# A change to a kernel

A Trainium2 kernel in raw Bass. Each change is traced through the code before it is run; then its result is given, and at the end why.

## The reference

~~~python
import numpy as np
import jax
import jax.numpy as jnp
def _softmax(x, axis=-1):
    return jax.nn.softmax(x, axis=axis)
def _gelu(x):
    return jax.nn.gelu(x, approximate=True)
def _silu(x):
    return jax.nn.silu(x)
def _sigmoid(x):
    return jax.nn.sigmoid(x)
def _layernorm(x, axis=-1, eps=1e-05):
    m = jnp.mean(x, axis=axis, keepdims=True)
    v = jnp.var(x, axis=axis, keepdims=True)
    return (x - m) / jnp.sqrt(v + eps)
def _scatter_add(tgt, idx, src, axis=0):
    return tgt.at[idx].add(src)
def _segment_sum(src, seg, n):
    return jax.ops.segment_sum(src, seg, n)
kernel_name = 'mk_gnn_ffn_d1_gnn_r8_7a2eb6'
def setup_inputs(seed: int=0):
    np.random.seed(seed)
    _w = jnp.asarray
    def _rec_inputs():
        import jax
        import jax.numpy as jnp
        _gk = jax.random.key(seed)
        x = -0.0002117 + 1 * jax.random.normal(jax.random.fold_in(_gk, 1), (1250, 1024), jnp.float32)
        src = jax.random.randint(jax.random.fold_in(_gk, 2), (40000,), 0, 1250, jnp.int32)
        dst = jnp.minimum((1250 * jax.random.uniform(jax.random.fold_in(_gk, 3), (40000,)) ** 2.0).astype(jnp.int32), 9999)
        _o = jnp.argsort(dst, stable=True)
        src = src[_o]
        dst = dst[_o]
        return (x, src, dst)
    x, src, dst = _rec_inputs()
    def _L0_gnn_setup():
        import jax, jax.numpy as jnp
        import numpy as np
        N_NODES = 3125
        N_EDGES = 50000
        D = 1024
        def _sage_layer(h, edge_src, edge_dst, deg_inv, W_self, W_neigh, b):
            msg = h[edge_src]
            agg = jax.ops.segment_sum(msg, edge_dst, num_segments=h.shape[0])
            mean = agg * deg_inv[:, None]
            return h @ W_self + mean @ W_neigh + b
        key = jax.random.key(seed)
        ks = jax.random.split(key, 8)
        s = 1.0 / np.sqrt(D)
        return {'x': jax.random.normal(ks[0], (N_NODES, D), dtype=jnp.float32), 'edge_src': jax.random.randint(ks[1], (N_EDGES,), 0, N_NODES, dtype=jnp.int32), 'edge_dst': jax.random.randint(ks[2], (N_EDGES,), 0, N_NODES, dtype=jnp.int32), 'W_self0': jax.random.normal(ks[3], (D, D), dtype=jnp.float32) * s, 'W_neigh0': jax.random.normal(ks[4], (D, D), dtype=jnp.float32) * s, 'b0': jnp.zeros((D,), dtype=jnp.float32), 'W_self1': jax.random.normal(ks[5], (D, D), dtype=jnp.float32) * s, 'W_neigh1': jax.random.normal(ks[6], (D, D), dtype=jnp.float32) * s, 'b1': jnp.zeros((D,), dtype=jnp.float32)}
    _L0_gnn_all = _L0_gnn_setup()
    _L0_gnn_in = {k: v for k, v in _L0_gnn_all.items() if k in ('W_self0', 'W_neigh0', 'b0', 'W_self1', 'W_neigh1', 'b1')}
    del _L0_gnn_all
    def _L0_ffn_setup():
        import jax, jax.numpy as jnp
        import numpy as np
        B, F, D, H, E, K = (4, 256, 1024, 256, 8, 2)
        key = jax.random.key(seed)
        ks = jax.random.split(key, 9)
        sc = lambda k, shape, fan_in: jax.random.normal(k, shape, jnp.float32) * fan_in ** (-0.5)
        return {'x': jax.random.normal(ks[0], (B, F, D), jnp.float32), 'rw1': sc(ks[1], (D, D), D), 'rb1': jnp.zeros((D,), jnp.float32), 'rw2': sc(ks[2], (D, E), D), 'rb2': jnp.zeros((E,), jnp.float32), 'ew1': sc(ks[3], (E, D, H), D), 'eb1': jnp.zeros((E, H), jnp.float32), 'ew2': sc(ks[4], (E, H, D), H), 'eb2': jnp.zeros((E, D), jnp.float32)}
    _L0_ffn_all = _L0_ffn_setup()
    _L0_ffn_in = {k: v for k, v in _L0_ffn_all.items() if k in ('rw1', 'rb1', 'rw2', 'rb2', 'ew1', 'eb1', 'ew2', 'eb2')}
    del _L0_ffn_all
    return {'x': x, 'src': src, 'dst': dst, 'L0_gnn_W_self0': _L0_gnn_in['W_self0'], 'L0_gnn_W_neigh0': _L0_gnn_in['W_neigh0'], 'L0_gnn_b0': _L0_gnn_in['b0'], 'L0_gnn_W_self1': _L0_gnn_in['W_self1'], 'L0_gnn_W_neigh1': _L0_gnn_in['W_neigh1'], 'L0_gnn_b1': _L0_gnn_in['b1'], 'L0_ffn_rw1': _L0_ffn_in['rw1'], 'L0_ffn_rb1': _L0_ffn_in['rb1'], 'L0_ffn_rw2': _L0_ffn_in['rw2'], 'L0_ffn_rb2': _L0_ffn_in['rb2'], 'L0_ffn_ew1': _L0_ffn_in['ew1'], 'L0_ffn_eb1': _L0_ffn_in['eb1'], 'L0_ffn_ew2': _L0_ffn_in['ew2'], 'L0_ffn_eb2': _L0_ffn_in['eb2']}
def reference(x, src, dst, L0_gnn_W_self0, L0_gnn_W_neigh0, L0_gnn_b0, L0_gnn_W_self1, L0_gnn_W_neigh1, L0_gnn_b1, L0_ffn_rw1, L0_ffn_rb1, L0_ffn_rw2, L0_ffn_rb2, L0_ffn_ew1, L0_ffn_eb1, L0_ffn_ew2, L0_ffn_eb2):
    import jax
    import jax.numpy as jnp
    def _L0_gnn_ref(x, edge_src, edge_dst, W_self0, W_neigh0, b0, W_self1, W_neigh1, b1):
        import jax, jax.numpy as jnp
        import numpy as np
        N_NODES = 3125
        N_EDGES = 50000
        D = 1024
        def _sage_layer(h, edge_src, edge_dst, deg_inv, W_self, W_neigh, b):
            msg = h[edge_src]
            agg = jax.ops.segment_sum(msg, edge_dst, num_segments=h.shape[0])
            mean = agg * deg_inv[:, None]
            return h @ W_self + mean @ W_neigh + b
        N = x.shape[0]
        deg = jax.ops.segment_sum(jnp.ones_like(edge_dst, dtype=x.dtype), edge_dst, num_segments=N)
        deg_inv = 1.0 / jnp.maximum(deg, 1.0)
        h = jax.nn.relu(_sage_layer(x, edge_src, edge_dst, deg_inv, W_self0, W_neigh0, b0))
        out = _sage_layer(h, edge_src, edge_dst, deg_inv, W_self1, W_neigh1, b1)
        return out
    def _L0_ffn_ref(x, rw1, rb1, rw2, rb2, ew1, eb1, ew2, eb2):
        import jax, jax.numpy as jnp
        import numpy as np
        B, F, D, H, E, K = (4, 256, 1024, 256, 8, 2)
        b, f, d = x.shape
        t = x.reshape(b * f, d)
        logits = jax.nn.silu(t @ rw1 + rb1) @ rw2 + rb2
        vals, idx = jax.lax.top_k(logits, K)
        rows = jnp.arange(t.shape[0])[:, None]
        masked = jnp.full_like(logits, -jnp.inf).at[rows, idx].set(vals)
        w = jax.nn.softmax(masked, axis=1)
        eh = jax.nn.silu(jnp.einsum('td,edh->teh', t, ew1) + eb1[None])
        eo = jnp.einsum('teh,ehd->ted', eh, ew2) + eb2[None]
        y = t + jnp.einsum('te,ted->td', w, eo)
        return y.reshape(b, f, d)
    x = x + _L0_gnn_ref(_layernorm(x, axis=-1), src, dst, L0_gnn_W_self0, L0_gnn_W_neigh0, L0_gnn_b0, L0_gnn_W_self1, L0_gnn_W_neigh1, L0_gnn_b1)
    x = x + _L0_ffn_ref(_layernorm(x, axis=-1)[None], L0_ffn_rw1, L0_ffn_rb1, L0_ffn_rw2, L0_ffn_rb2, L0_ffn_ew1, L0_ffn_eb1, L0_ffn_ew2, L0_ffn_eb2)[0]
    return x
_drawn_inputs = setup_inputs
def setup_inputs(seed=0):
    import zlib
    import numpy as np
    out = dict(_drawn_inputs(seed))
    spreads = {'L0_gnn_b0': (0.0, 0.1),
     'L0_gnn_b1': (0.0, 0.1),
     'L0_ffn_rb1': (0.0, 0.1),
     'L0_ffn_rb2': (0.0, 0.1),
     'L0_ffn_eb1': (0.0, 0.422),
     'L0_ffn_eb2': (0.0, 0.1)}
    factors = {}
    for name, (base, spread) in spreads.items():
        noise = np.random.default_rng([zlib.crc32(name.encode()), seed]).standard_normal(out[name].shape)
        drawn = base * np.exp(spread * noise) if base else spread * noise
        out[name] = jnp.asarray(drawn.astype(out[name].dtype))
    for name, factor in factors.items():
        out[name] = (out[name] * factor).astype(out[name].dtype)
    return out
~~~

## The kernel

This version passes the check below. Parts that the changes do not touch are left out, as marked.

~~~python
from contextlib import ExitStack
import concourse.bass as bass
from concourse import mybir
F32 = mybir.dt.float32
F32R = mybir.dt.float32r
BF16 = mybir.dt.bfloat16
F16 = mybir.dt.float16
I32 = mybir.dt.int32
U16 = mybir.dt.uint16
ALU = mybir.AluOpType
ACT = mybir.ActivationFunctionType
AX = mybir.AxisListType
ds = bass.ds
N = 1250
D = 1024
P = 125
NT = N // P
# ... lines 18 to 22 left out
NW = N // W
# ... lines 24 to 41 left out
NX = 8
HID = 256
AHEAD = 4
TOP = 2
M = 256
NS = (TOP * N + NX * (M - 1)) // M
SUB = M // 128
# ... lines 49 to 62 left out
def build(nc, I, out):
    ctx = ExitStack()
    with ctx:
# ... lines 66 to 100 left out
        h_hi = H("h_hi", [128, KT, N], F32R)
        h_lo = H("h_lo", [128, KT, N], F32R)
        adj = Region(R_A)("adj", [P, NT, N], F32R)
# ... lines 104 to 138 left out
        L = Region(R_ACC)
        xn = L("xn", [P, 2, D], F32)
        xin = L("xin", [P, AHEAD, D], F32)
        L = Region(R_SLAB)
# ... lines 143 to 145 left out
        L = Region(R_WORK)
        yT = L("yT", [128, N], F32)
        self_part = L("self_part", [128, N], F32)
        dinv_row = L("dinv_row", [128, N], F32)
        y_hi = L("y_hi", [P, NT, 128], F32R)
        y_lo = L("y_lo", [P, NT, 128], F32R)
        L = Region(R_ACC)
        layer_out = L("layer_out", [128, N], F32)
        L = Region(R_ACC)
        yT0 = L("yT0", [128, N], F32)
        self0 = L("self0", [128, N], F32)
        y_hi0 = L("y_hi0", [P, NT, 128], F32R)
        y_lo0 = L("y_lo0", [P, NT, 128], F32R)
        L = Region(R_H)
        h1 = L("h1", [128, KT, N], F32)
# ... lines 161 to 164 left out
        for name, at in zip(("wn", "ws"), n1_at):
            L = Region(at)
# ... lines 167 to 170 left out
        L = Region(n1_at[0] + 8 * KT * TW)
        b1t = L("b1t", [P, TW], F32)
        assert L.at <= R_A
        L = Region(R_ACC)
# ... lines 175 to 177 left out
        L = Region(R_WORK)
# ... lines 179 to 184 left out
        L = Region(n1_at[1])
# ... lines 186 to 190 left out
        for u, at in enumerate(rw_at):
            L = Region(at)
# ... lines 193 to 196 left out
        L = Region(R_A)
        hidden = L("hidden", [128, 2, N], F32)
        base = L("base", [P, 2, D], F32)
        hd_hi = L("hd_hi", [128, 2, N], F32R)
        hd_lo = L("hd_lo", [128, 2, N], F32R)
        lg16 = L("lg16", [2 * NX, N], F32)
# ... lines 203 to 206 left out
        ids_i = S("ids_i", [128, NS * SUB], I32)
        to_i = S("to_i", [128, NS * SUB], I32)
        padi = S("padi", [128, NS * SUB], I32)
        padf = S("padf", [128, NS * SUB], F32)
        tok_of = S("tok_of", [128, NS * SUB], F32)
        slot_w = S("slot_w", [128, NS * SUB], F32)
        step_x = S("step_x", [1, NS], I32)
        w3 = S("w3", [P, 3, TOP * NT], BF16)
        parts3 = S("parts3", [128, 3 * NS * SUB], F32)
        S = Region(R_ACC + 33824)
        toki = S("toki", [P, TOP, NT, 2], I32)
        tok16 = S("tok16", [P, TOP, NT, 2], F16)
# ... lines 219 to 222 left out
        stepi = S("stepi", [1, NS], I32)
        stepm = S("stepm", [1, NS], F32)
        before = S("before", [P, P], F32)
# ... lines 226 to 232 left out
        peak = S("peak", [P, TOP, NT], F32)
# ... lines 234 to 236 left out
        sel = S("sel", [P, TOP, NT, NX], BF16)
# ... lines 238 to 244 left out
        chosen = S("chosen", [P, TOP, NT, NX], F32)
        slotf = S("slotf", [P, TOP, NT], F32)
        weight = S("weight", [P, TOP, NT], F32)
        share = S("share", [P, NT], F32)
        block_ = S("block_", [P, TOP, NT], F32)
        block2 = S("block2", [P, TOP * NT, 2], F16)
        slot2 = S("slot2", [P, TOP * NT, 2], F16)
        step_past = S("step_past", [1, NS, NX - 1], F32)
        step_f = S("step_f", [1, NS], F32)
        block_hot = S("block_hot", [P, TOP * NT, NS * SUB], F16)
        block_tok = S("block_tok", [P, TOP * NT, NS * SUB], F16)
        place_hot = S("place_hot", [P, TOP * NT, 128], F16)
        assert S.at <= R_WORK
        S = Region(R_WORK + 8800)
        place_b = S("place_b", [P, TOP * NT, 128], BF16)
        block_w = S("block_w", [P, TOP * NT, 3, NS * SUB], BF16)
# ... lines 261 to 268 left out
        x_rows = S("x_rows", [128, 2, SUB, D], F32)
# ... lines 270 to 277 left out
        o_rows = S("o_rows", [128, 2, SUB, D], F32)
        assert S.at <= R_CONST
        ps = ctx.enter_context(nc.psum_tensor("ps", [128, 8, 512], F32))
        y_d = nc.dram_tensor("y_d", (KT, 2, P, NT, 128), F32, kind="Internal").ap()
        self_d = nc.dram_tensor("self_d", (KT, 128, N), F32, kind="Internal").ap()
        x2_d = nc.dram_tensor("x2_d", (N, D), F32, kind="Internal").ap()
        t_d = nc.dram_tensor("t_d", (N, D), F32, kind="Internal").ap()
# ... lines 285 to 289 left out
        def wait_apart(e, sem, value):
            e.wait_ge(sem, value)
            e.sem_inc(s_none, 1)
        @on("gpsimd")
        def _(e):
# ... lines 295 to 297 left out
            e.affine_select(out=ident[:], in_=ident[:], compare_op=ALU.not_equal, fill=1.0, base=0,
                            pattern=[[-1, 128]], channel_multiplier=1).then_inc(s_id, 1)
# ... lines 300 to 314 left out
        def _(e):
# ... lines 316 to 321 left out
            e.activation(adj[:].rearrange("p t n -> p (t n)"), zero[0:P, :].to_broadcast([P, NT * N]), ACT.Copy).then_inc(s_az, 1)
        @on("gpsimd")
        def _(e):
            e.memset(d_next[:], 1 << 20).then_inc(s_ones, 1)
            e.iota(seq_i[:], [[1, KW]], base=0, channel_multiplier=0).then_inc(s_iota, 1)
            e.iota(step_i[:], [[1, FAST]], base=0, channel_multiplier=0).then_inc(s_iota, 1)
            e.iota(edge_i[:], [[1, 1]], base=0, channel_multiplier=W).then_inc(s_iota, 1)
# ... lines 329 to 333 left out
            e.affine_select(out=earlier[:], in_=earlier[:], compare_op=ALU.is_gt, fill=0.0, base=0,
                            pattern=[[1, NW]], channel_multiplier=-1).then_inc(s_iota, 1)
            e.affine_select(out=differ[:], in_=ident[0:NW, 0:NW], compare_op=ALU.not_equal, fill=-1.0, base=-1,
                            pattern=[[1, NW]], channel_multiplier=-1).then_inc(s_iota, 1)
        @on("vector")
        def _(e):
# ... lines 340 to 344 left out
            def link(ins):
                n[0] += 1
                ins.then_inc(s_tb, 1)
                e.wait_ge(s_tb, n[0])
            def rounded(out, in_, d):
                link(e.tensor_scalar(out, in_, 1.0 / d, 0.5 / d - 0.5, ALU.mult, ALU.add))
                link(e.tensor_scalar(out, out, ROUND, ROUND, ALU.add, ALU.subtract))
# ... lines 352 to 356 left out
            link(e.tensor_scalar(high, low, float(W), None, ALU.add))
# ... lines 358 to 363 left out
            link(e.tensor_tensor(runs, e0, c0, ALU.subtract))
            link(e.tensor_scalar(runs, runs, 1.0 / G, 0.5 - 0.5 / G, ALU.mult, ALU.add))
            link(e.tensor_scalar(runs, runs, ROUND, ROUND, ALU.add, ALU.subtract))
            e.sem_inc(s_ecast, 1)
# ... lines 368 to 370 left out
            link(e.scalar_tensor_tensor(out=scol[:, 0:NCH], in0=key[:, 0:NCH], scalar=-float(P), in1=scol[:, 0:NCH],
                                        op0=ALU.mult, op1=ALU.add))
            link(e.scalar_tensor_tensor(out=key[:, 0:NCH], in0=key[:, 0:NCH], scalar=float(W), in1=dcol[:],
                                        op0=ALU.mult, op1=ALU.add))
            rounded(part[:], dcol[:], W)
            link(e.scalar_tensor_tensor(out=key[:, 0:NCH], in0=part[:], scalar=float(SPAN - W), in1=key[:, 0:NCH],
                                        op0=ALU.mult, op1=ALU.add))
            e.wait_ge(s_etp, 4)
            link(e.tensor_copy(first_, ps[0:NW, 4, 0:1]))
            link(e.scalar_tensor_tensor(out=o, in0=first_, scalar=-float(G), in1=c0, op0=ALU.mult, op1=ALU.add))
            e.sem_inc(s_ecast, 1)
# ... lines 382 to 384 left out
            link(e.tensor_scalar(past_d[:], past[:], dd, None, ALU.mult))
            e.sem_inc(s_ecast, 1)
# ... lines 387 to 389 left out
            e.sem_inc(s_ecast, 1)
            e.wait_ge(s_etp, 6)
            link(e.tensor_scalar(window[:], ps[0:P, 5, 0:FAST], -float(SPAN), float(SPAN), ALU.mult, ALU.add))
            link(e.tensor_scalar(tabj[:], ps[0:1, 5, 0:FAST], 1.0, None, ALU.subtract))
# ... lines 394 to 396 left out
            link(e.tensor_scalar(col[0:1, 13:14], col[0:1, 14:15], float(NCH), None, ALU.mult))
            link(e.scalar_tensor_tensor(out=junk[0:1, 0:FAST], in0=step_n[0:1, :], scalar=float(G),
                                        in1=ps[0:1, 5, 256:256 + FAST], op0=ALU.mult, op1=ALU.add))
            link(e.tensor_scalar(tabc[:], junk[0:1, 0:FAST], col[0:1, 13:14], float(NCH), ALU.max, ALU.min))
            link(e.memset(col[:, 9:10], 0.0))
            link(e.memset(col[:, 15:16], -float(SPAN)))
# ... lines 403 to 430 left out
        def rest_slab(e, u, done, value):
            e.wait_ge(done, value)
            e.tensor_tensor(w_lo[:, u, :, :], w_raw[:, u, :, :], w_hi[:, u, :, :].bitcast(F32), ALU.subtract).then_inc(done, 1)
# ... lines 434 to 451 left out
        def layer_norm(tag, src, between):
# ... lines 453 to 484 left out
            def _(e):
# ... lines 486 to 492 left out
                def low(i, u):
                    for g in range(2):
                        e.wait_ge(hi, 2 * i + g + 1)
                        e.tensor_tensor(part_of(h_lo, i, g), bank(u, g), part_of(h_hi, i, g).bitcast(F32),
                                        ALU.subtract).then_inc(lo, 1)
                def inverse(i, u):
# ... lines 499 to 501 left out
                    e.scalar_tensor_tensor(out=rstd[:, u, 2:3], in0=mv[:, u, 0:1], scalar=-1.0,
                                           in1=rstd[:, u, 1:2], op0=ALU.mult, op1=ALU.mult).then_inc(st, 1)
# ... lines 504 to 545 left out
        def early(e, lo, i):
            if i == 5:
                e.wait_ge(lo, 8)
                e.wait_ge(l0_wok[0], 2)
                e.sem_inc(l0_zfull, 3)
# ... lines 551 to 561 left out
        class Counts:
# ... lines 563 to 568 left out
            def start(self, e):
                e.sem_inc(self.hot, self.ring)
                e.sem_inc(self.prod, self.ring)
                e.sem_inc(self.took, 2)
            def place(self, e, n, b, c, base):
# ... lines 574 to 576 left out
                e.activation(key_now[:, b, :, :], twice(key), ACT.Identity, bias=base).then_inc(self.now, 1)
# ... lines 578 to 605 left out
        def unsorted(engine):
            @on(engine)
            def _(e):
# ... lines 609 to 613 left out
                base = col[:, 9:10]
                flag = e.value_load(flagi[0:1, 0:1], min_val=0, max_val=1)
                with e.If(flag):
                    with e.Fori(0, NW) as j:
                        n = j * ROUNDS
                        with e.Fori(0, ROUNDS // (2 * PAIR)) as r:
                            for b in range(0, 2 * PAIR, PAIR):
                                at = r * (2 * PAIR) + b
                                for i in range(PAIR):
                                    if engine == "scalar":
                                        any_order.place(e, n + at + i, b + i, (at + i) * G, base)
# ... lines 625 to 630 left out
                        if engine == "scalar":
                            wait_apart(e, any_order.now, n + ROUNDS)
                            e.activation(base, base, ACT.Identity, bias=col[:, 15:16]).then_inc(moved, 1)
# ... lines 634 to 636 left out
                with e.Else():
                    e.sem_inc(s_none, 1)
                if engine == "vector":
                    e.sem_inc(s_any, 1)
# ... lines 641 to 676 left out
        def _(e):
            e.sem_inc(x_free, 3)
            e.sem_inc(own_out, 3)
            e.sem_inc(t_free, 1)
# ... lines 681 to 773 left out
        def _(e):
            def low(m, g):
                e.wait_ge(t_hi, 3 * m + g + 1)
                to, bank = high_group(e, g, y_lo0)
                e.tensor_tensor(to, bank, high_group(e, g, y_hi0)[0].bitcast(F32), ALU.subtract).then_inc(t_free, 1)
# ... lines 779 to 788 left out
            def body(m, last):
                for t in range(SLOTS):
# ... lines 791 to 803 left out
                    if last and t == 10:
                        e.wait_ge(by_order.took, FAST + 2)
                        e.sem_inc(s_acc, 1)
            tiles(e, body)
        @on("sync")
        def _(e):
            e.sem_inc(y_st, 16)
# ... lines 811 to 823 left out
        def _(e):
# ... lines 825 to 828 left out
            with e.Else():
                e.sem_inc(s_deg, 3)
# ... lines 831 to 881 left out
        def third_low(e, v, q):
            w = THIRDS[q][1]
            e.wait_ge(n1_whi, 2 * q + v + 1)
            e.tensor_tensor(n1_lo[v][:, :, 0:w], n1_raw[v][:, :, 0:w], n1_hi[v][:, :, 0:w].bitcast(F32),
                            ALU.subtract).then_inc(n1_wlo, 1)
# ... lines 887 to 899 left out
        def tile_low(e, n, k0=0, k1=KT):
            i, u = n % NT, n % 2
            e.tensor_tensor(hs_lo[:, u, k0:k1, :], h1[:, k0:k1, tile_of(i)], hs_hi[:, u, k0:k1, :].bitcast(F32),
                            ALU.subtract).then_inc(hs_l, 1)
# ... lines 904 to 919 left out
        def _(e):
            e.wait_ge(s_acc, 1)
            e.wait_ge(y_st, 48 * (KT - 1) + 16)
            e.sem_inc(u_done, 3)
# ... lines 924 to 961 left out
        def _(e):
            def total(n, banks, self_, between=lambda c: None):
                for c, (a, w) in enumerate(COLS):
# ... lines 965 to 967 left out
                    e.tensor_tensor(layer_out[:, a:a + w], ps[:, banks[c], 0:w], dinv_row[:, a:a + w], ALU.mult).then_inc(part_done, 1)
# ... lines 969 to 1037 left out
        r_log = sem("r_log")
# ... lines 1039 to 1042 left out
        CHUNKS = 3 * KT
# ... lines 1044 to 1112 left out
        def _(e):
# ... lines 1114 to 1121 left out
            def base_load(j):
# ... lines 1123 to 1126 left out
                by_rows(e, base[:, u, :], x2_d[tile_of(j), :], b_in[u])
            def based(j):
                u = j % 2
                e.wait_ge(b_in[u], 32 * (j // 2) + 32)
                e.tensor_scalar(base[:, u, :], base[:, u, :], rstd2[:, j, 3:4], rstd2[:, j, 2:3],
                                ALU.mult, ALU.add).then_inc(l2_sum, 1)
                e.wait_ge(l2_sum, j + 1)
                by_rows(e, out[tile_of(j), :], base[:, u, :], b_st[u])
# ... lines 1135 to 1145 left out
        def _(e):
# ... lines 1147 to 1221 left out
            def logits(i):
# ... lines 1223 to 1228 left out
                e.matmul(ps[0:NX, 5 + c, 0:w], rwp[:, m, 0:NX], hd_lo[:, u, a:a + w], start=False, stop=(m == KT - 1),
                         skip_group_check=True).then_inc(r_log, 1)
# ... lines 1231 to 1255 left out
            for i in range(3, CHUNKS):
# ... lines 1257 to 1260 left out
            logits(CHUNKS - 2)
            e.wait_ge(r_hid, CHUNKS - 3)
            e.wait_ge(r_hh, CHUNKS + 1)
            turned_logits(0, 3)
            logits(CHUNKS - 1)
            e.wait_ge(r_hh, CHUNKS + 2)
            turned_logits(3, 6)
            e.wait_ge(r_hh, CHUNKS + 3)
            turned_logits(6, NT).then_inc(r_log, 1)
        @on("scalar")
        def _(e):
# ... lines 1272 to 1301 left out
            def hidden_high(i):
# ... lines 1303 to 1306 left out
                if i >= 6:
                    wait_apart(e, r_log, i - 5)
                e.activation(hd_hi[:, u, a:a + w], hidden[:, u, a:a + w], ACT.Copy).then_inc(r_hh, 1)
            def logits_out(c):
                a, w = COLS[c]
                wait_apart(e, r_log, CHUNKS - 2 + c)
# ... lines 1313 to 1354 left out
        def _(e):
# ... lines 1356 to 1359 left out
            def summed(n, cols):
# ... lines 1361 to 1364 left out
                e.scalar_tensor_tensor(out=cols, in0=ps[0:P, 2 + n % 2, 0:w], scalar=dinv_c[:, j:j + 1], in1=s_rows1[:, j, 0:w],
                                       op0=ALU.mult, op1=ALU.add).then_inc(s_agg, 1)
            def inverse(j):
# ... lines 1368 to 1371 left out
                e.scalar_tensor_tensor(out=rstd2[:, j, 2:3], in0=mv[:, u, 0:1], scalar=-1.0,
                                       in1=rstd2[:, j, 1:2], op0=ALU.mult, op1=ALU.mult).then_inc(l2_v, 1)
            def low(j, gs=range(2)):
                for g in gs:
                    e.wait_ge(hi, 2 * j + g + 1)
                    e.tensor_tensor(turned_part(h_lo, j, g), turn_bank(j % 2, g), turned_part(h_hi, j, g).bitcast(F32),
                                    ALU.subtract).then_inc(lo, 1)
            def slab_low_r(m):
                u = m % 2
                e.wait_ge(r_whi, m + 1)
                e.tensor_tensor(rw_lo[u][:], rw_raw[u][:], rw_hi[u][:].bitcast(F32), ALU.subtract).then_inc(r_wlo, 1)
            def hidden_low(i):
# ... lines 1384 to 1387 left out
                e.tensor_tensor(hd_lo[:, u, a:a + w], hidden[:, u, a:a + w], hd_hi[:, u, a:a + w].bitcast(F32),
                                ALU.subtract).then_inc(r_hl, 1)
            e.wait_ge(s_dc, 2)
            for q in range(NQ):
                w = THIRDS[q][1]
                for i in range(NT):
                    n = NT * q + i
                    e.wait_ge(z_h, n + 1)
                    e.tensor_tensor(z_lo[:, i, 0:w], ps[0:P, n % 2, 0:w], z_hi[:, i, 0:w].bitcast(F32),
                                    ALU.subtract).then_inc(z_l, 1)
                    e.wait_ge(sn_full, n + 1)
                    e.wait_ge(s_x, 3 * q + group_of(i) + 1)
                    e.tensor_tensor(s_rows1[:, i, 0:w], ps[0:P, 2 + n % 2, 0:w], s_rows1[:, i, 0:w], ALU.add).then_inc(s_own, 1)
                    if n + 2 < NT * NQ:
                        e.wait_ge(hs_h, n + 5)
                        tile_low(e, n + 2)
                for j in range(NT):
                    n = NT * q + j
                    if q < NQ - 1:
                        summed(n, s_rows1[:, j, 0:w])
                        moments(n, s_rows1[:, j, 0:w])
                        if j == 5:
                            third_low(e, 0, q + 1)
                        if j == NT - 2:
                            third_low(e, 1, q + 1)
                        continue
                    if used(j):
                        e.wait_ge(x3_st[SLOT[j]], 32 * used(j))
                    cols = rowbuf[SLOT[j]][:, LATER:D]
                    summed(n, cols)
                    moments(n, cols)
                    e.wait_ge(s_mom, n + 1)
                    e.bn_aggr(mv[:, j % 2, :], stats2[:, j, :, :].rearrange("p a b -> p (a b)")).then_inc(l2_v, 1)
                    if j >= 2:
                        low(j - 2, [0])
                    inverse(j)
                    if j >= 2:
                        low(j - 2, [1])
                    if j == 4:
                        slab_low_r(0)
                        e.wait_ge(r_pair, 1)
                        e.tensor_tensor(rwp[:, :, NX:2 * NX], rw2[:], rwp[:, :, 0:NX].bitcast(F32), ALU.subtract).then_inc(r_pair, 1)
            low(NT - 2)
            low(NT - 1)
            hidden_low(0)
            e.tensor_scalar(rstd2[:, :, 3:4], rstd2[:, :, 1:2], 1.0, None, ALU.add).then_inc(l2_v, 1)
            e.wait_ge(l2_v, 3 * NT + 1)
            for m in range(KT):
                if m > 0:
                    hidden_low(3 * m)
                if m + 1 < KT:
                    slab_low_r(m + 1)
                hidden_low(3 * m + 1)
                hidden_low(3 * m + 2)
            e.wait_ge(r_log, CHUNKS + 1)
        def base_stored(e):
            for u in range(2):
                e.wait_ge(b_st[u], 32 * (NT // 2))
        g_c = sem("g_c")
        g_v = sem("g_v")
        g_ls = sem("g_ls")
        g_act = sem("g_act")
        g_dve = sem("g_dve")
        g_pe = sem("g_pe")
        g_x = sem("g_x")
        g_ok = sem("g_ok")
        g_eb = sem("g_eb")
        g_to = sem("g_to")
        g_sl = sem("g_sl")
        NB_ = NS * SUB
        ALLC = TOP * NT
        @on("sync")
        def _(e):
            e.dma_start(rb2b[:], I["L0_ffn_rb2"].partition_broadcast(P)).then_inc(g_eb, 16)
            e.dma_start(eb1c[:], I["L0_ffn_eb1"].rearrange("e (k p) -> p (e k)", p=128),
                        allow_slow_non_contiguous=True).then_inc(g_eb, 16)
        @on("gpsimd")
        def _(e):
            for u in range(2):
                e.wait_ge(t_st[u], 32 * (NT // 2))
            e.wait_ge(tp, 2 * NT)
# ... lines 1469 to 1477 stand in the diff
            e.affine_select(out=belowm[:], in_=belowm[:], compare_op=ALU.is_gt, fill=0.0, base=0,
                            pattern=[[1, NX], [-1, NX]], channel_multiplier=0).then_inc(g_c, 1)
            e.affine_select(out=before[:], in_=before[:], compare_op=ALU.is_gt, fill=0.0, base=0,
                            pattern=[[1, P]], channel_multiplier=-1).then_inc(g_c, 1)
            e.tensor_copy(tok16[:], toki[:]).then_inc(g_c, 1)
            e.tensor_copy(seqh[:], seqi[:]).then_inc(g_c, 1)
            e.tensor_copy(padf[:], padi[:]).then_inc(g_c, 1)
            e.tensor_copy(code[:], codei[:]).then_inc(g_c, 1)
            e.tensor_copy(stepm[:], stepi[:]).then_inc(g_c, 1)
            e.wait_ge(g_c, 15)
            e.tensor_copy(before_b[:], before[:]).then_inc(g_c, 1)
            e.memset(same[:], 0.0).then_inc(g_c, 1)
            for t in range(NT):
                e.wait_ge(g_c, 17 + t)
                e.affine_select(out=same[:], in_=same[:], compare_op=ALU.not_equal, fill=1.0, base=-NX * t,
                                pattern=[[-1, NX]], channel_multiplier=1).then_inc(g_c, 1)
            e.wait_ge(g_c, 17 + NT)
            e.tensor_copy(same_b[:], same[:]).then_inc(g_c, 1)
            e.affine_select(out=later[:], in_=same[:].rearrange("p (t n) -> p t n", t=1).to_broadcast([NT * NX, NT, NX]),
                            compare_op=ALU.is_gt, fill=0.0, base=0, pattern=[[NX, NT], [0, NX]], channel_multiplier=-1).then_inc(g_c, 1)
            e.wait_ge(g_c, 19 + NT)
            e.tensor_copy(later_b[:], later[:].rearrange("p t n -> p (t n)")).then_inc(g_c, 1)
        @on("vector")
        def _(e):
            n = [0]
            def link(ins):
                n[0] += 1
                ins.then_inc(g_v, 1)
                e.wait_ge(g_v, n[0])
            e.wait_ge(g_c, 20 + NT)
            e.wait_ge(g_eb, 32)
            over = lambda ap, t: ap.rearrange("p (a n) -> p a n", a=1).to_broadcast([P, t, NX])
            each = lambda ap: ap.rearrange("p (t a) -> p t a", a=1).to_broadcast([P, NT, NX])
            halves = ps[0:P, 0, 0:2 * NT * NX].rearrange("p (t a n) -> p t a n", a=2, n=NX)
            link(e.tensor_tensor(logit[:], halves[:, :, 0, :], over(rb2b[:], NT), ALU.add))
            link(e.tensor_tensor(logit[:], halves[:, :, 1, :], logit[:], ALU.add))
            def first_of(c, values):
                link(e.tensor_reduce(peak[:, c, :], values, AX.X, ALU.max))
                link(e.tensor_tensor(coded[:], values, each(peak[:, c, :]), ALU.is_equal))
                link(e.tensor_tensor(coded[:], coded[:], over(code[:], NT), ALU.mult))
                link(e.tensor_reduce(best[:], coded[:], AX.X, ALU.max))
            first_of(0, logit[:])
            link(e.tensor_tensor(sel[:, 0], coded[:], each(best[:]), ALU.is_equal))
            link(e.scalar_tensor_tensor(out=rest[:], in0=sel[:, 0], scalar=-3.0e38, in1=logit[:], op0=ALU.mult, op1=ALU.add))
            first_of(1, rest[:])
            e.tensor_tensor(sel[:, 1], coded[:], each(best[:]), ALU.is_equal).then_inc(g_dve, 1)
            e.tensor_tensor(less[:], logit[:], each(peak[:, 0, :]), ALU.subtract).then_inc(g_ls, 1)
            e.wait_ge(g_pe, 1)
            e.tensor_copy(counts[:], ps[0:NT * NX, 1, 0:P]).then_inc(g_dve, 1)
            e.wait_ge(g_pe, 2)
            link(e.tensor_scalar(steps[:], ps[0:P, 2, 0:NX], 1.0 / M, 0.5 - 0.5 / M, ALU.mult, ALU.add))
            link(e.tensor_scalar(steps[:], steps[:], ROUND, ROUND, ALU.add, ALU.subtract))
            link(e.tensor_tensor(below[:], belowm[:], over(steps[:], NX), ALU.mult))
            link(e.tensor_reduce(first[:], below[:], AX.X, ALU.add))
            e.wait_ge(g_pe, 3)
            link(e.tensor_tensor(cum[:], ps[0:P, 7, 0:NT * NX].rearrange("p (t n) -> p t n", n=NX), over(first[:], NT), ALU.add))
            both = lambda t: t[:].rearrange("p (c t) n -> p c t n", c=1).to_broadcast([P, TOP, NT, NX])
            link(e.tensor_tensor(chosen[:], sel[:], both(cum), ALU.mult))
            link(e.tensor_reduce(slotf[:], chosen[:], AX.X, ALU.add))
            flat = lambda t: t[:].rearrange("p c t -> p (c t)")
            twice = lambda t: flat(t).rearrange("p (i a) -> p i a", a=1).to_broadcast([P, ALLC, 2])
            link(e.tensor_scalar(block_[:], slotf[:], 1.0 / 128, 0.5 / 128 - 0.5, ALU.mult, ALU.add))
            link(e.tensor_scalar(block2[:], twice(block_), ROUND, ROUND, ALU.add, ALU.subtract))
            link(e.scalar_tensor_tensor(out=slot2[:], in0=block2[:], scalar=-128.0, in1=twice(slotf), op0=ALU.mult, op1=ALU.add))
            pairs = lambda t, w, i=ALLC: t.rearrange("p i (a x) -> p i a x", a=1).to_broadcast([P, i, w // 2, 2])
            row = lambda w, i=ALLC: seqh[:, 0:w].rearrange("p (i v x) -> p i v x", i=1, x=2).to_broadcast([P, i, w // 2, 2])
            wide = lambda t: t.rearrange("p i (v x) -> p i v x", x=2)
            link(e.tensor_tensor(wide(block_hot[:]), row(NB_), pairs(block2[:], NB_), ALU.is_equal))
            e.tensor_tensor(wide(block_tok[:]), wide(block_hot[:]),
                            pairs(tok16[:].rearrange("p c t x -> p (c t) x"), NB_), ALU.mult).then_inc(g_dve, 1)
            fst = first[0:1, 1:NX].rearrange("p (a n) -> p a n", a=1).to_broadcast([1, NS, NX - 1])
            link(e.tensor_tensor(step_past[:], fst, stepm[:].rearrange("p (n a) -> p n a", a=1).to_broadcast([1, NS, NX - 1]), ALU.is_le))
            link(e.tensor_reduce(step_f[:], step_past[:], AX.X, ALU.add))
            e.tensor_copy(step_x[:], step_f[:]).then_inc(g_x, 1)
            for c in range(TOP):
                half = slice(c * NT, (c + 1) * NT)
# ... lines 1554 to 1565 stand in the diff
            link(e.tensor_tensor(share[:], weight[:, 0, :], weight[:, 1, :], ALU.add))
            link(e.reciprocal(share[:], share[:]))
            link(e.tensor_tensor(weight[:], weight[:], share[:].rearrange("p (c t) -> p c t", c=1).to_broadcast([P, TOP, NT]), ALU.mult))
            for i in range(3):
                link(e.tensor_copy(w3[:, i, :], flat(weight)))
                if i < 2:
                    link(e.tensor_tensor(flat(weight), flat(weight), w3[:, i, :], ALU.subtract))
            for i in range(3):
                e.tensor_tensor(block_w[:, :, i, :], block_hot[:],
                                w3[:, i, :].rearrange("p (i a) -> p i a", a=1).to_broadcast([P, ALLC, NB_]), ALU.mult).then_inc(g_dve, 1)
        @on("scalar")
        def _(e):
            e.wait_ge(g_ls, 1)
            e.activation(less[:], less[:], ACT.Exp).then_inc(g_act, 1)
            e.wait_ge(g_dve, 5)
            e.activation(place_b[:], place_hot[:], ACT.Copy).then_inc(g_act, 1)
        @on("tensor")
        def _(e):
            e.wait_ge(g_dve, 1)
            flat_sel = lambda c: sel[:, c].rearrange("p t n -> p (t n)")
            for c in range(TOP):
                mm = e.matmul(ps[0:NT * NX, 1, 0:P], flat_sel(c), all_b[:], start=(c == 0), stop=(c == TOP - 1))
            mm.then_inc(g_pe, 1)
            for c in range(TOP):
                e.matmul(ps[0:P, 7, 0:NT * NX], before_b[:], flat_sel(c), start=(c == 0), stop=False)
            e.wait_ge(g_dve, 2)
            e.matmul(ps[0:P, 2, 0:NX], counts[:], same_b[:], start=True, stop=True).then_inc(g_pe, 1)
            e.matmul(ps[0:P, 7, 0:NT * NX], counts[:], later_b[:], start=False, stop=True).then_inc(g_pe, 1)
            e.wait_ge(g_dve, 3)
            for i in range(ALLC):
                if i % NT == 0:
                    e.wait_ge(g_dve, 4 + i // NT)
                mm = e.matmul(ps[:, 4, 0:NB_], place_hot[:, i, :], block_tok[:, i, :], start=(i == 0),
                              stop=(i == ALLC - 1))
            mm.then_inc(g_pe, 1)
            e.wait_ge(g_dve, 8)
            e.wait_ge(g_act, 2)
            for i in range(ALLC):
                mm = e.matmul(ps[:, 6, 0:3 * NB_], place_b[:, i, :], block_w[:, i].rearrange("p a n -> p (a n)"),
                              start=(i == 0), stop=(i == ALLC - 1))
            mm.then_inc(g_pe, 1)
        m_win = [[sem(f"m_win{w}{u}") for u in range(2)] for w in range(2)]
        m_whi = [sem(f"m_whi{w}") for w in range(2)]
        m_wlo = [sem(f"m_wlo{w}") for w in range(2)]
        m_eb = sem("m_eb")
        m_kept = sem("m_kept")
        m_xin = [[sem(f"m_xin{u}{b}") for b in range(SUB)] for u in range(2)]
        m_tx = sem("m_tx")
        m_xhi = sem("m_xhi")
        m_xlo = sem("m_xlo")
        m_g1 = sem("m_g1")
        m_h = sem("m_h")
        m_hhi = sem("m_hhi")
        m_hlo = sem("m_hlo")
        m_g2 = sem("m_g2")
        m_out = sem("m_out")
        m_st = [[sem(f"m_st{u}{b}") for b in range(SUB)] for u in range(2)]
        NB = SUB * 2
        LATE = 5
        w1_view, w2_view = I["L0_ffn_ew1"], I["L0_ffn_ew2"]
        def gated(e):
            e.wait_ge(g_x, 1)
            base_stored(e)
            for u in range(2):
                e.wait_ge(t_st[u], 32 * (NT // 2))
        @on("sync")
        def _(e):
            gated(e)
            for w in range(2):
                e.sem_inc(m_wlo[w], 2)
            def head(s, u, q):
                x = e.value_load(step_x[0:1, ds(s, 1)], min_val=0, max_val=NX - 1)
                for w, (raw, view) in enumerate(((w1_raw, w1_view), (w2_raw, w2_view))):
                    if s == 0 and w == 1:
                        for b in range(SUB):
                            e.wait_ge(m_xin[0][b], 16)
                    e.wait_ge(m_wlo[w], s + 1)
                    e.dma_start(raw[:, u], view[ds(x, 1)].rearrange("a p k n -> p (a k) n")).then_inc(m_win[w][u], 16)
            pipeline(e, NS, (0, head))
        @on("gpsimd")
        def _(e):
            gated(e)
            e.wait_ge(g_ok, 1)
            e.sem_inc(m_tx, 8)
            def scatter(s, u, q):
                for b in range(SUB):
                    if s > 0:
                        e.wait_ge(m_st[1 - u][b], 16 * (q + u))
                e.sem_inc(m_kept, 1)
                for b in range(SUB):
                    wait_apart(e, m_out, NB * s + 2 * b + 2 + 2 * NB)
                    e.indirect_dma_start(out=out[:, :], out_offset=bass.IndirectOffsetOnAxis(ap=to_i[:, s * SUB + b:s * SUB + b + 1], axis=0),
                                         in_=o_rows[:, u, b, :], in_offset=None,
                                         compute_op=ALU.add).then_inc(m_st[u][b], 16)
            def head(s, u, q):
# ... lines 1661 to 1667 stand in the diff
                    e.wait_ge(g_to, 1)
                if t >= LATE:
                    scatter(t - LATE, (t - LATE) % 2, (t - LATE) // 2)
                if t < NS:
                    head(t, t % 2, t // 2)
        @on("tensor")
        def _(e):
            gated(e)
            e.sem_inc(m_xlo, 2)
            e.sem_inc(m_h, 2)
            e.sem_inc(m_g1, 4)
            e.sem_inc(m_g2, 2 * NB)
            def turn(s, u, q, groups=range(4)):
                if groups[0] == 0:
                    for b in range(SUB):
                        e.wait_ge(m_xin[u][b], 16 * q + 16)
                for g in groups:
                    e.wait_ge(m_xlo, 4 * s + g + 1)
                    for k in range(2):
                        for b in range(SUB):
                            mm = e.transpose(ps[:, g % 2, k * M + 128 * b:k * M + 128 * b + 128],
                                             x_rows[:, u, b, 128 * (2 * g + k):128 * (2 * g + k + 1)], ident[:])
                    mm.then_inc(m_tx, 1)
            def head(s, u, q):
                e.wait_ge(m_wlo[0], s + 3)
                e.wait_ge(m_xlo, 4 * s + 4 + 2)
                for j in range(HK):
                    e.wait_ge(m_h, HK * s + j + 1)
                    n = 0
                    for k in range(KT):
                        for wt, xt in ((w1_hi, xt_hi), (w1_hi, xt_lo), (w1_lo, xt_hi)):
                            n += 1
                            mm = e.matmul(ps[:, 2 + j, 0:M], wt[:, u, k, 128 * j:128 * j + 128], xt[:, u, k, :],
                                          start=(n == 1), stop=(n == 3 * KT))
                    mm.then_inc(m_g1, 1)
                    if not isinstance(s, int) or s < NS - 1:
                        turn(s + 1, 1 - u, q + u, range(2 * j, 2 * j + 2))
            def tail(s, u, q):
                e.wait_ge(m_hlo, s + 1)
                e.wait_ge(m_wlo[1], s + 3)
                for b in range(SUB):
                    for half in range(2):
                        e.wait_ge(m_out, NB * s + NB + 2 * b + half + 1)
                        n = 0
                        for j in range(HK):
                            for ht, wt in ((hid_hi, w2_hi), (hid_hi, w2_lo), (hid_lo, w2_hi)):
                                n += 1
                                mm = e.matmul(ps[:, 4 + 2 * b + half, :], ht[:, u, j, 128 * b:128 * b + 128],
                                              wt[:, u, j, 512 * half:512 * half + 512], start=(n == 1), stop=(n == 3 * HK))
                        mm.then_inc(m_g2, 1)
            turn(0, 0, 0)
            skewed(e, NS, head, tail)
        def more(s):
            return not isinstance(s, int) or s < NS - 1
        group = lambda t, u, g: t[:, u, 2 * g:2 * g + 2, :]
        bank = lambda g: ps[:, g % 2, :].rearrange("p (k n) -> p k n", k=2)
        @on("scalar")
        def _(e):
            gated(e)
            e.wait_ge(g_eb, 32)
            def w1(s, u, q):
                e.wait_ge(m_win[0][u], 16 * q + 16)
                e.wait_ge(m_g1, HK * s + HK)
                e.activation(w1_hi[:, u], w1_raw[:, u], ACT.Copy).then_inc(m_whi[0], 1)
            def w2(s, u, q):
                e.wait_ge(m_win[1][u], 16 * q + 16)
                e.wait_ge(m_g2, NB * s + NB)
                e.activation(w2_hi[:, u], w2_raw[:, u], ACT.Copy).then_inc(m_whi[1], 1)
            def rows(s, u, q, groups=range(4)):
                for g in groups:
                    e.wait_ge(m_tx, 4 * s + g + 1 + 8)
                    e.activation(group(xt_hi, u, g), bank(g), ACT.Copy).then_inc(m_xhi, 1)
# ... lines 1740 to 1752 left out
            def shift(s, u, q):
                x = e.value_load(step_x[0:1, ds(s, 1)], min_val=0, max_val=NX - 1)
                e.wait_ge(m_kept, s + 1)
                for b in range(SUB):
                    e.activation(o_rows[:, u, b, :], eb2_all[:, ds(x, 1), :].rearrange("p a n -> p (a n)"), ACT.Copy,
                                 scale=slot_w[:, ds(s * SUB + b, 1)]).then_inc(m_eb, 1)
            e.sem_inc(m_out, 2 * NB)
            w1(0, 0, 0)
            rows(0, 0, 0)
            e.wait_ge(g_to, 2)
            e.wait_ge(g_b2, 16)
            pipeline(e, NS, (1, shift), (0, head))
        @on("vector")
        def _(e):
            gated(e)
            def w(i, raw, hi, lo, s, u, q):
                e.wait_ge(m_whi[i], s + 1)
                e.tensor_tensor(lo[:, u], raw[:, u], hi[:, u].bitcast(F32), ALU.subtract).then_inc(m_wlo[i], 1)
            def rows(s, u, q, groups=range(4)):
                for g in groups:
                    e.wait_ge(m_xhi, 4 * s + g + 1)
                    e.tensor_tensor(group(xt_lo, u, g), bank(g), group(xt_hi, u, g).bitcast(F32), ALU.subtract).then_inc(m_xlo, 1)
            def head(s, u, q):
# ... lines 1776 to 1778 left out
                e.tensor_tensor(hid_lo[:, u], hid[:, u], hid_hi[:, u].bitcast(F32), ALU.subtract).then_inc(m_hlo, 1)
# ... lines 1780 to 1782 left out
            def tail(s, u, q):
                for b in range(SUB):
                    e.wait_ge(m_eb, SUB * s + b + 1)
                    for half in range(2):
                        e.wait_ge(m_g2, NB * s + 2 * b + half + 1 + 2 * NB)
                        cols = o_rows[:, u, b, 512 * half:512 * half + 512]
                        e.scalar_tensor_tensor(out=cols, in0=ps[:, 4 + 2 * b + half, :], scalar=slot_w[:, ds(s * SUB + b, 1)],
                                               in1=cols, op0=ALU.mult, op1=ALU.add).then_inc(m_out, 1)
# ... lines 1791 to 1793 left out
            e.tensor_copy(parts3[:], ps[:, 6, 0:3 * NB_]).then_inc(g_sl, 1)
            e.wait_ge(g_sl, 1)
            e.tensor_tensor(slot_w[:], parts3[:, 2 * NB_:3 * NB_], parts3[:, NB_:2 * NB_], ALU.add).then_inc(g_sl, 1)
            e.wait_ge(g_sl, 2)
            e.tensor_tensor(slot_w[:], slot_w[:], parts3[:, 0:NB_], ALU.add).then_inc(g_to, 1)
            skewed(e, NS, head, tail)
        @on("sync")
        def _(e):
            for u in range(2):
                for b in range(SUB):
                    e.wait_ge(m_st[u][b], 16 * ((NS + 1 - u) // 2))
# ... lines 1805 to 1816 left out
def kernel(**inputs):
# ... lines 1818 to 1829 left out
    out = nc.dram_tensor("out_0", (N + 128 * SUB, D), F32, kind="ExternalOutput").ap()
    build(nc, aps, out)
    r = run_bass_kernel_spmd(nc, [arrays], core_ids=[0])
    return r.results[0]["out_0"][0:N]
~~~

## The check

Each version is built for the chip and then run in the instruction-level simulator with its race detector on. The run must end, and the outputs must be finite and agree with the reference within bounds. A version can fail by a data race, a semaphore race, a deadlock, NaN or inf, wrong values, a read of memory that it has not written, or a refusal by the build. The simulator fills memory that was never written with NaN and refuses most reads of bytes that still belong to an earlier tile. The race detector takes semaphore waits and drains, with what follows from them, as order. Queue order serves between TensorE's matmuls and transposes, except in the row-tile case below; on another engine it does not order a compute instruction's write after an earlier compute instruction's read, whatever the distance. It also counts as data races, when nothing orders them, two engines on one PSUM bank and 32-partition quadrant, reads included; two matmuls from different row tiles of one tiling mode into one bank and quadrant; and two Pool instructions in which different Q7 cores both read or both write the same 16 partitions, the cores being counted from each operand's start partition. A wait on an engine's compute instruction covers its earlier compute instructions. Most reads of SBUF or PSUM bytes last written under another tensor's name are refused, padding included.

## Change 1, to the kernel above

~~~diff
--- before.py
+++ after.py
@@ -1469,9 +1469,9 @@
             e.memset(belowm[:], float(M)).then_inc(g_c, 1)
             e.memset(before[:], 1.0).then_inc(g_c, 1)
             e.memset(all_b[:], 1.0).then_inc(g_c, 1)
-            e.iota(toki[:], [[0, TOP], [P, NT], [0, 2]], base=1, channel_multiplier=1).then_inc(g_c, 1)
+            e.iota(toki[:], [[0, TOP], [-P, NT], [0, 2]], base=N, channel_multiplier=-1).then_inc(g_c, 1)
             e.iota(seqi[:], [[1, 128]], base=0, channel_multiplier=0).then_inc(g_c, 1)
-            e.iota(padi[:], [[0, NS], [128, SUB]], base=N + 1, channel_multiplier=1).then_inc(g_c, 1)
+            e.iota(padi[:], [[0, NS], [128, SUB]], base=0, channel_multiplier=1).then_inc(g_c, 1)
             e.iota(codei[:], [[-1, NX]], base=NX, channel_multiplier=0).then_inc(g_c, 1)
             e.iota(stepi[:], [[M, NS]], base=0, channel_multiplier=0).then_inc(g_c, 1)
             e.wait_ge(g_c, 8)
@@ -1554,12 +1554,11 @@
                 e.tensor_tensor(wide(place_hot[:, half, :]), row(128, NT), pairs(slot2[:, half, :], 128, NT),
                                 ALU.is_equal).then_inc(g_dve, 1)
             e.wait_ge(g_pe, 4)
-            e.tensor_scalar(ids_i[:], ps[:, 4, 0:NB_], 1.0, 0.0, ALU.subtract, ALU.max).then_inc(g_ok, 1)
-            link(e.tensor_copy(tok_of[:], ps[:, 4, 0:NB_]))
-            link(e.scalar_tensor_tensor(out=padf[:], in0=tok_of[:], scalar=0.0, in1=padf[:],
+            e.tensor_scalar(ids_i[:], ps[:, 4, 0:NB_], -1.0, float(N), ALU.mult, ALU.add).then_inc(g_ok, 1)
+            link(e.tensor_scalar(tok_of[:], ps[:, 4, 0:NB_], -1.0, float(N), ALU.mult, ALU.add))
+            link(e.scalar_tensor_tensor(out=padf[:], in0=tok_of[:], scalar=float(N), in1=padf[:],
                                         op0=ALU.is_equal, op1=ALU.mult))
-            e.scalar_tensor_tensor(out=to_i[:], in0=tok_of[:], scalar=-1.0, in1=padf[:],
-                                   op0=ALU.add, op1=ALU.add).then_inc(g_to, 1)
+            e.tensor_tensor(to_i[:], tok_of[:], padf[:], ALU.add).then_inc(g_to, 1)
             e.wait_ge(g_act, 1)
             link(e.tensor_tensor(chosen[:], sel[:], both(less), ALU.mult))
             link(e.tensor_reduce(weight[:], chosen[:], AX.X, ALU.add))
@@ -1661,7 +1660,8 @@
                 wait_apart(e, m_tx, 4 * s + 4)
                 for b in range(SUB):
                     e.indirect_dma_start(out=x_rows[:, u, b, :], out_offset=None, in_=t_d[:, :],
-                                         in_offset=bass.IndirectOffsetOnAxis(ap=ids_i[:, s * SUB + b:s * SUB + b + 1], axis=0)).then_inc(m_xin[u][b], 16)
+                                         in_offset=bass.IndirectOffsetOnAxis(ap=ids_i[:, s * SUB + b:s * SUB + b + 1], axis=0),
+                                         bounds_check=N - 1, oob_is_err=False).then_inc(m_xin[u][b], 16)
             e.sem_inc(m_kept, 1)
             for t in range(NS + LATE):
                 if t == LATE:
~~~

### Trace

1. The diff by hunk.
   - `toki` iota: pattern step P becomes -P, base 1 becomes N, channel multiplier 1 becomes -1. It feeds `tok16` and then `block_tok`.
   - `padi` iota: base N + 1 becomes 0. It feeds `padf`.
   - `ids_i`: `subtract 1, max 0` becomes `mult -1, add N`. It still increments `g_ok`.
   - `tok_of`: a copy of bank 4 becomes the same affine form. The `padf` comparison scalar moves from 0.0 to N.
   - `to_i`: a three-operand form becomes `tensor_tensor(tok_of + padf)`. It still increments `g_to`.
   - Gather in Pool's `head`: `bounds_check=N - 1, oob_is_err=False` is added. It touches `x_rows`, `t_d`, `ids_i` and `m_xin`.

2. `toki` values. For partition p and tile t the value is N - 125t - p.
   - At p=0, t=0 it is 1250. At p=62, t=5 it is 1250 - 625 - 62 = 563. At p=124, t=9 it is 1250 - 1125 - 124 = 1.
   - The old value was token + 1, and the new one is N - token, over the same range 1..1250.
   - `tok16` is F16, which is exact on integers to 2048. Zero stays reserved for slots without a token.
   - The pair of equal halves `[0, 2]` is kept. Closed by the range.

3. Bank 4. The matmul is `place_hot[:, i, :]` against `block_tok[:, i, :]`, accumulated over ALLC = 20 passes with start at i=0 and stop at i=19.
   - A slot gets at most one nonzero product, so it holds N - token, or 0 when it has no token.
   - The readers sit behind `e.wait_ge(g_pe, 4)`, as before. Only the vector engine reads it here, so no new bank pairing appears.

4. `ids_i` values, from `-1 * v + N`.
   - v=1250 gives 0. v=563 gives 687. v=1 gives 1249. An empty slot, v=0, gives 1250.
   - Formerly the empty slot gave max(-1, 0) = 0, a legal row of `t_d`. Now it gives 1250, one past the last row of `t_d`, whose shape is (N, D).
   - The conversion to I32 acts on exact integers. The operand forms, two immediates on a PSUM source and one SBUF destination, are the same kind as the replaced line.

5. `tok_of`, `padf` and `to_i`.
   - `tok_of` is the token, or 1250 for an empty slot. `padf` becomes (tok_of == 1250) * padi, where padi is 128b + p in 0..255.
   - An empty slot scatters to row 1250 + (0..255), so at most 1505. `out` has N + 128 * SUB = 1506 rows.
   - The old form was -1 + 1251 + 128b + p, which is the same row. Within one DMA of 128 indices all rows stay distinct.
   - The `padf` update is linked, so `g_v` orders it before the `to_i` instruction. The linked `tok_of` write comes before that.
   - `to_i` still raises `g_to` once, and the later `slot_w` increment supplies the second count. These values and counts agree.

6. Pool counts of `g_c`. Both altered iotas still increment once each, so `e.wait_ge(g_c, 8)` and `e.wait_ge(g_c, 15)` see unchanged totals. `padf` is copied on Pool after those waits, and the vector side waits for `g_c` at 20 + NT. No semaphore change arises.

7. The gather with an index past the bound. Is 1250 an error access? `oob_is_err=False` asks for no error, and `N - 1` = 1249 excludes the index, so row 1250 of `t_d` is not read. The consequence is that no source row is delivered for that slot, and the 4 KiB row of `x_rows[:, u, b, :]` at that partition is left as it was. The semaphore `m_xin[u][b]` is still expected at 16 for the instruction, since completion is what it counts. The Trainium skill does not say how a skipped index treats its destination.

8. How many empty slots occur, and when? NS = (2500 + 8 * 255) // 256 = 4540 // 256 = 17 steps, or 4352 slots for 2500 assignments, so 1852 slots are empty.
   - `steps` rounds each expert up to a multiple of 256. The mean expert load is about 312, which takes two steps: 256 rows, then 56 rows and 200 empty ones.
   - Step 0 uses u=0 and step 1 uses u=1, each the first use of its half. With a load near 312, `x_rows[:, 1, 0]` has partitions 56..127 unwritten and `x_rows[:, 1, 1]` has all 128 unwritten.
   - With expert 0 below 256, step 0 has the gaps itself. Only a load of at least 512 for expert 0 would fill both halves first.

9. Who else writes `x_rows`? In Pool's block the printed order is `gated`, `wait_ge(g_ok, 1)`, `sem_inc(m_tx, 8)`, then `head` with its `wait_apart` and the gathers. The printed stage has no memset of `x_rows`, and the diff adds none. In the old kernel every row got at least row 0 of `t_d`, so a prior fill was not needed there. `x_rows` is a tensor of the late region `S`, laid over space that other phases used; the exact bytes are in left-out lines.

10. Who reads the gaps? `turn` waits for `m_xin[u][b]` at 16q + 16 and then transposes `x_rows[:, u, b, 128 * (2g + k):...]` with all 128 partitions, against `ident`.
    - For step 1 this reads 56..127 of b=0 and the whole of b=1. No mask limits the read to filled partitions.
    - Those bytes are either never written (NaN) or last written under an earlier tensor's name, and the check refuses most reads of the latter.
    - Could zero weights save it? `slot_w` is 0 for an empty slot, but it is applied in `tail`, long after the transpose, and 0 times NaN is NaN. The bad rows would scatter only to rows 1250 and up, which `[0:N]` discards. That limits wrong values but does not undo the read itself.

11. Later uses. By step 2 a half's gap may hold an older step's tokens under the name `x_rows`. Those give finite results with weight 0 into discarded rows, so steady state would be harmless. The exposure is the first use of each half.

12. Weighing. Arithmetic, semaphores and scatter rows agree with the old kernel. The deciding fault is the gather that skips empty slots while the transposes read all 128 partitions. It is met in step 0 or 1 on every schedule for ordinary expert loads, as a read of bytes the tensor has not written. NaN is the next form if the bytes were never used at all. The remaining doubt is whether the simulator counts a skipped row as written. The forecast is a refused read.

Verdict before the run: it reads memory that it has not written, or goes out of bounds (chance of passing: 23 in 100).

### Result

The version produced NaN or inf.

~~~text
NonfiniteError: ps has 12 nan elements, 0.018310546875%
~~~

## Trying a fix

Step 10 found this fault: `turn` transposes unfilled rows of `x_rows`. The message's 12 NaNs are 0.0183% of 65,536 elements, likely one 128 × 512 bank of `ps`. The cure can define both halves before their first gather; Pool can do so after `g_ok`.

~~~diff
--- before.py
+++ after.py
@@ -1646,4 +1646,6 @@
             gated(e)
             e.wait_ge(g_ok, 1)
+            e.memset(x_rows[:], 0.0).then_inc(g_ok, 1)
+            e.wait_ge(g_ok, 2)
             e.sem_inc(m_tx, 8)
             def scatter(s, u, q):
~~~

Skipped rows now hold zeros or older finite tokens, and their slots carry weight 0. The memset covers exactly the bytes that the first two steps' gathers may write after the same gate, so it needs no further release. Its increment of `g_ok` follows the count of 1 and precedes the wait for 2. The remaining risks are an unprinted user of `g_ok` and the simulator's treatment of skipped indices. Chance of passing: 85 in 100.

The patched version passed the check.

The run confirms that zeroing both halves of `x_rows` before the first gather ends the NaNs; the patched version was not run on a chip. It cures the fault: transposes now read defined rows, and empty gathers are still skipped. The first gathers now also wait for the memset, through `g_ok` at 2. Capping `ids_i` at N - 1 would also do, but would give up the skip.

## Why change 1 failed

A skipped index leaves its destination as it was, so a reader that takes all 128 partitions needs every one of them defined beforehand. That rule comes from the added gather arguments, the full-width reads in `turn` and the run. Before the change `ALU.max` with 0.0 turned each empty slot's index into the legal row 0, so every gather filled every partition.

Chip harm is unclear: empty slots scatter to rows from 1250, which `[0:N]` drops, but the Trainium skill's page on TensorE gives a transpose as `in.T @ identity`, which contracts over slots, and whether stale NaN would spread there was not run.

The trace in hindsight. The cause was right, but the form named first was not: step 12's "The forecast is a refused read" met a NaN report, the form it ranked next. Steps 4 and 10 decided it.

Step 8: "Only a load of at least 512 for expert 0 would fill both halves first" is false: expert 0 with exactly 256 and expert 1 with at least 256 also fill steps 0 and 1.

Step 11: "The exposure is the first use of each half" is false as a bound on the gap: at step 8's loads of 312 every odd step up to 15 leaves `x_rows[:, 1, 1]` unfilled, so it is still undefined at later uses.

Step 9 rested on left-out lines for what lay under `x_rows`. The result shows that a skipped row does not come out as freshly written finite data. Whether the simulator counts such a row as written, step 12's doubt, stays open, since the patched version writes the rows itself. One row of NaN alone would put 256 NaNs into a bank of `turn`, so the 12 reported do not look like rows that were never written; what those bytes held rests on left-out lines.

Step 6: "`padf` is copied on Pool after those waits" is false: the copy stands after `e.wait_ge(g_c, 8)` but before `e.wait_ge(g_c, 15)`, whose total includes its increment. The counts still agree.

To carry over. When a gather's padding indices are moved past a bounds check that skips them, check that the destination rows were filled with finite data before any reader takes all 128 partitions.
